# A change to a kernel

A Trainium2 kernel in raw Bass. Each change is traced through the code before it is run; then its result is given, and at the end why.

## The inputs

From the reference program:

~~~python
kernel_name = 'mk_macaron_d1_jaxref_r8_61f9f3'
~~~

The reference program's inputs, by name, type and shape:

~~~text
L0_attn_hidden_states: float32 [16, 256, 256]
L0_attn_W_in: float32 [256, 1064]
L0_attn_conv_w: float32 [544, 4]
L0_attn_conv_b: float32 [544]
L0_attn_A_log: float32 [8]
L0_attn_D_skip: float32 [8]
L0_attn_dt_bias: float32 [8]
L0_attn_norm_w: float32 [512]
L0_attn_W_out: float32 [512, 256]
L0_ffn_Wg: float32 [2, 256]
L0_ffn_W0a: float32 [512, 256]
L0_ffn_b0a: float32 [512]
L0_ffn_W0b: float32 [256, 512]
L0_ffn_b0b: float32 [256]
L0_ffn_W1a: float32 [512, 256]
L0_ffn_b1a: float32 [512]
L0_ffn_W1b: float32 [256, 512]
L0_ffn_b1b: float32 [256]
~~~

## The kernel

This version passes the check below. Parts that the changes do not touch are left out, as marked.

~~~python
from contextlib import ExitStack
import concourse.bass as bass
from concourse import mybir
F32 = mybir.dt.float32
F32R = mybir.dt.float32r
ALU = mybir.AluOpType
ACT = mybir.ActivationFunctionType
P = 128
BATCH, SEQ, D = 16, 256, 256
TOKENS = BATCH * SEQ
BLOCK = 512
NBLK = TOKENS // BLOCK
TPB = BLOCK // P
SPB = BLOCK // SEQ
NTILE = TOKENS // P
KD = D // P
FF = 512
NEXP = 2
HT = NEXP * FF // P
DI = 512
NQ = DI // P
NH, HD = 8, 64
NS = 16
TAPS = 4
EPS = 1e-5
W_X, W_G, W_BC, W_DT, W_COLS = 0, DI, 2 * DI, 2 * DI + P, 2 * DI + P + NH
C_ROW = 32
# ... lines 28 to 31 left out
K_ID, K_TRI, K_SUF, K_MASK, K_NF, K_END = 0, 4 * P, 5 * P, 6 * P, 10 * P, 10 * P + 1
A_LOW, A_HIGH = 60.0, 28.7
FAST = 200.0
def macaron(nc, x, wa, wb, win, wout, params, consts, bout, out):
    ctx = ExitStack()
    with ctx:
        def sb(name, cols, dt=F32):
            return ctx.enter_context(nc.sbuf_tensor(name, [P, cols], dt))
        def sem(name):
            return ctx.enter_context(nc.semaphore(name))
        X = sb("X", NTILE * D)[:, :].rearrange("p (n d) -> p n d", d=D)
# ... lines 43 to 88 left out
        DEC = sb("DEC", 4 * NTILE * NH)
# ... lines 90 to 109 left out
        with nc.sbuf_tensor("hid_hi", [P, HT * BLOCK], F32R) as hh, nc.sbuf_tensor("hid_lo", [P, HT * BLOCK], F32R) as hl:
# ... lines 111 to 115 left out
        M = [M0, sb("M1", NH * P)]
# ... lines 117 to 123 left out
        bank = [ctx.enter_context(nc.psum_tensor(f"bank{n}", [P, 512], F32)) for n in range(8)]
# ... lines 125 to 134 left out
        def Phase(name, events):
            return {e: sem(f"{name}_{e}") for e in events}
# ... lines 137 to 142 left out
        def dve_stats(v, f, s, blk, mvs, wait):
            wait()
            for t in range(TPB):
                ins = v.bn_stats(st6[:, t, :], X[:, blk * TPB + t, :])
            ins.then_inc(f["bn"], 1)
            v.wait_ge(f["bn"], s + 1)
            v.memset(veps[:, :], EPS)
            for t in range(TPB):
                ins = v.bn_aggr(mvs[:, t, :], st6[:, t, :])
            ins.then_inc(f["mv"], 1)
            v.wait_ge(f["mv"], s + 1)
            v.tensor_tensor(veps[:, :], veps[:, :], mvs[:, :, 1], ALU.add).then_inc(f["stats"], 1)
        def pool_rstd(g, f, s, dst):
            g.wait_ge(f["stats"], s + 1)
            g.tensor_tensor(dst, veps[:, :], mhalf[:, :], ALU.pow).then_inc(f["rstd"], 1)
        def dve_apply(v, f, s, blk, mean, rs, first):
            v.wait_ge(f["rstd"], s + 1)
            if not first:
                v.wait_ge(f["xt"], 2 * s)
            for t in range(TPB):
                ins = v.tensor_scalar(xn[:, t, :], X[:, blk * TPB + t, :], mean(t), rs(t),
                                      ALU.subtract, ALU.mult)
            ins.then_inc(f["xn"], 1)
        def pe_turn(pe, f, s, first, banks=ring):
            pe.wait_ge(f["xn"], s + 1)
            for k in range(KD):
                if not first:
                    pe.wait_ge(f["xlo"], 2 * s - 1 + k)
                for t in range(TPB):
                    ins = pe.transpose(banks[k][:, t * P:(t + 1) * P], xn[:, t, k * P:(k + 1) * P], ident)
                ins.then_inc(f["xt"], 1)
        def act_hi(a, f, s, banks=ring, dst=xt_hi):
            for k in range(KD):
                a.wait_ge(f["xt"], 2 * s + k + 1)
                a.activation(dst[:, k, :], banks[k][:, :], ACT.Copy).then_inc(f["xhi"], 1)
        def dve_lo(v, f, s, banks=ring, hi=xt_hi, dst=xt_lo):
            for k in range(KD):
                v.wait_ge(f["xhi"], 2 * s + k + 1)
                v.tensor_tensor(dst[:, k, :], banks[k][:, :], hi[:, k, :].bitcast(F32),
                                ALU.subtract).then_inc(f["xlo"], 1)
        def product(pe, dst, lhs, rhs, ks):
            ks = list(ks)
            for n, k in enumerate(ks):
                pe.matmul(dst, lhs(0, k), rhs(0, k), start=(n == 0), stop=False)
                pe.matmul(dst, lhs(0, k), rhs(1, k), start=False, stop=False)
                ins = pe.matmul(dst, lhs(1, k), rhs(0, k), start=False, stop=(n == len(ks) - 1))
            return ins
# ... lines 190 to 192 left out
        def own(dt, i):
            return 2 * i - 1 if dt else i
        def pe_gate(pe, f, i, dt, first):
            s = 0 if first else own(dt, i)
            pe.wait_ge(f["xlo"], 2 * s + 2)
            if not first:
                pe.wait_ge(f["gate_read"], i)
            product(pe, gatep[0:NEXP, :], lambda a, k: wg2[a][:, k, :], lambda a, k: xt[a][:, k, :],
                    range(KD)).then_inc(f["gate_rows"], 1)
        def pe_ffn(pe, f, i, dt, first, last):
# ... lines 203 to 216 left out
            for t in range(TPB):
# ... lines 218 to 228 left out
                if t == 0:
                    if dt and not first:
                        pe_dt(pe, f, 2 * i, i - 1)
                    if not last:
                        pe_turn(pe, f, own(dt, i + 1), False)
                    elif dt:
                        pe_turn_mix(pe, 0, True)
        def pe_columns(pe, f, what, b, bank, rows, n):
            pe.wait_ge(f[what + "_sb"], b + 1)
            for t in range(TPB):
                ins = pe.matmul(bank[:, t * n:(t + 1) * n], rows[0:n, t * P:(t + 1) * P], ident[0:n, 0:n],
                                start=True, stop=True)
            ins.then_inc(f[what], 1)
        def pe_dt(pe, f, s, b, xt=xt):
            pe.wait_ge(f["xlo"], 2 * s + 2)
            pe.wait_ge(f["dt_read"], b)
            product(pe, dtp[0:NH, :], lambda a, k: wi2[a][:, k, W_DT:W_DT + NH], lambda a, k: xt[a][:, k, :],
                    range(KD)).then_inc(f["dt_rows"], 1)
        def act_rows(a, f, what, b, bank, rows, n):
            a.wait_ge(f[what + "_rows"], b + 1)
            a.activation(rows[0:n, :], bank[0:n, :], ACT.Copy).then_inc(f[what + "_sb"], 1)
        def act_ffn(a, f, i, dt, first, last):
            act_rows(a, f, "gate", i, gatep, gate_rows, NEXP)
            for m in range(HT):
                n = i * HT + m
                a.wait_ge(f["l1"], n + 1)
                if not (first and m < 2):
                    a.wait_ge(f["hlo"], n - 1)
                func = ACT.Gelu if m < HT // NEXP else ACT.Relu
                a.activation(hid[m % 2], l1p[m % 2][:, :], func, bias=prm[:, Q_B0 + m:Q_B0 + m + 1]).then_inc(f["act"], 1)
                a.wait_ge(f["act"], n + 1)
# ... lines 260 to 265 left out
        def dve_ffn(v, f, i, dt, first, last):
# ... lines 267 to 275 left out
            def lo(m):
                v.wait_ge(f["hhi"], i * HT + m + 1)
                v.tensor_tensor(hid_lo[:, m, :], hid[m % 2], hid_hi[:, m, :].bitcast(F32),
                                ALU.subtract).then_inc(f["hlo"], 1)
            def combine(t):
                n = i * TPB + t
                v.wait_ge(f["l2"], n + 1)
                v.wait_ge(f["xb"], n + 1)
                v.scalar_tensor_tensor(out=part[:, t % 2, :], in0=l2p[t % 2][:, 0:D], scalar=m0h[:, t:t + 1],
                                       in1=xb[:, t, :], op0=ALU.mult, op1=ALU.add).then_inc(f["half"], 1)
                v.wait_ge(f["half"], n + 1)
                v.scalar_tensor_tensor(out=X[:, i * TPB + t, :], in0=l2p[t % 2][:, D:2 * D], scalar=m1h[:, t:t + 1],
                                       in1=part[:, t % 2, :], op0=ALU.mult, op1=ALU.add).then_inc(f["comb"], 1)
# ... lines 289 to 302 left out
            if not last:
                dve_apply_own(v, f, own(dt, i + 1), i + 1)
            elif dt:
                v.wait_ge(f["xt"], 4 * i + 2)
                dve_mix_xn(v, 0, True)
            combine(0)
            if not last:
                dve_lo(v, f, own(dt, i + 1))
            elif dt:
                dve_xt_lo(v, 0)
            for t in range(1, TPB):
# ... lines 314 to 316 left out
        def dve_stats_own(v, f, s, blk, first=False):
            def there():
                if f is fa:
                    if isinstance(blk, int):
                        v.wait_ge(s_x[blk], 16)
                    else:
                        for n in range(NBLK):
                            v.wait_ge(s_x[n], 16)
                else:
                    v.wait_ge(mx["fin"], (blk + 1) * TPB if isinstance(blk, int) else NTILE)
            dve_stats(v, f, s, blk, mv, there)
        def dve_apply_own(v, f, s, blk, first=False):
            dve_apply(v, f, s, blk, lambda t: mv[:, t, 0:1], lambda t: rstd[:, t:t + 1], first)
        def dve_stats_mixer(v, f, i, s=None):
            b = i - 1
            dve_stats(v, f, 2 * i if s is None else s, b, mvm,
                      lambda: v.wait_ge(f["comb"], i * TPB))
            v.tensor_copy(mv2[:, bass.ds(b * TPB, TPB), :], mvm[:, :, :]).then_inc(f["mvkept"], 1)
        def dve_apply_mixer(v, f, s, b, first=False):
            v.wait_ge(f["mvkept"], b + 1)
            dve_apply(v, f, s, b, lambda t: mv2[:, b * TPB + t, 0:1],
                      lambda t: rstd2[:, bass.ds(b * TPB + t, 1)], first)
        def dve_dt_read(v, f, b):
            v.wait_ge(f["dt"], b + 1)
            v.tensor_copy(dt_raw[:, bass.ds(b * TPB * NH, TPB * NH)], dtp[:, 0:TPB * NH]).then_inc(f["dt_read"], 1)
# ... lines 342 to 357 left out
        def blocks(eng, step):
            step(0, True, False)
            with eng.Fori(1, NBLK - 1) as i:
                step(i, False, False)
            step(NBLK - 1, False, True)
# ... lines 363 to 367 left out
        SLOTS = ["T0", "T1", "BC", "x0", "x1", "x2", "x3", "S", "BCT", "g0", "g1", "CPT", "g2", "g3"]
        CONVS = ["BC", "x0", "x1", "x2", "x3"]
        PER = len(SLOTS) // 2
        def slot(i, what):
            j = SLOTS.index(what)
            return j % 2, i * PER + j // 2
        def fill(pe, sl, first=False):
            b, n = sl
            if not first:
                pe.wait_ge(free[b], n)
            return ring[b], full[b]
        def filled(eng, sl):
            b, n = sl
            eng.wait_ge(full[b], n + 1)
            return ring[b], free[b]
        def emptied(eng, sl):
            b, n = sl
            eng.wait_ge(free[b], n + 1)
        def pe_inproj(pe, sl, col, first=False):
            dst, done = fill(pe, sl, first)
            product(pe, dst[:, :], lambda a, k: wi2[a][:, k, col:col + P],
                    lambda a, k: xt[a][:, k, :], range(KD)).then_inc(done, 1)
        def pe_turn_mix(pe, i, first):
            pe.wait_ge(mx["xn"], i + 1)
            for k in range(KD):
                dst, done = fill(pe, slot(i, f"T{k}"), first)
                for t in range(TPB):
                    ins = pe.transpose(dst[:, t * P:(t + 1) * P], xn[:, t, k * P:(k + 1) * P], ident)
                ins.then_inc(done, 1)
        def pe_conv_in(pe, i, n):
            if n == 0:
                for k in range(KD):
                    emptied(pe, slot(i, f"T{k}"))
            pe_inproj(pe, slot(i, CONVS[n]), W_X + (n - 1) * P if n else W_BC)
        def pe_decay(pe, i, c, first):
            for half in range(2):
                if c == 0 and half == 0:
                    pe.wait_ge(mx["dec"], i + 1)
                if not (first and c == 0):
                    pe.wait_ge(mx["scan"], (i * TPB + c) * 2 + half - 1)
                for h in range(4):
                    ins = pe.transpose(decp[half][:, h * P:(h + 1) * P],
                                       dec_b[:, 0, c, 4 * half + h:4 * half + h + 1].broadcast_to([P, P]), ident)
                ins.then_inc(mx["decp"], 1)
        def pe_px(pe, i, c, first):
            if c == 0:
                pe.wait_ge(mx["silu"], (i + 1) * NQ)
            if not (first and c == 0):
                pe.wait_ge(mx["xdt"], i * TPB + c)
            for q in range(NQ):
                ins = pe.transpose(pxp[:, q * P:(q + 1) * P], xs[:, q, c * P:(c + 1) * P], ident)
            ins.then_inc(mx["px"], 1)
        def pe_state(pe, i, s, first):
            c = 2 * s
            pe.wait_ge(mx["xdt"], i * TPB + c + 1)
            if s == 0:
                pe.wait_ge(mx["bwcp"], i + 1)
            if not (first and s == 0):
                pe.wait_ge(mx["hst"], i * SPB + s)
            pe.matmul(hp[:, :], bw[:, s * P:(s + 1) * P], xdt[c % 2], start=True, stop=True).then_inc(mx["hp"], 1)
# ... lines 428 to 447 left out
        def pe_out(pe, n, b, first=False):
            if not first:
                pe.wait_ge(mx["fin"], n)
            pe.wait_ge(mx["ssq"], n + 1)
            pe.matmul(op[:, D:D + 1], ssq[b][:, :], ones[:, :], start=True, stop=True)
            pe.wait_ge(mx["ylo"], n + 1)
            product(pe, op[:, 0:D], lambda a, k: y2[a][b][:, k * P:(k + 1) * P],
                    lambda a, k: wo2[a][:, k, :], range(NQ)).then_inc(mx["op"], 1)
        def pe_mix(pe, i, first, last):
            n0 = i * TPB
            dst, done = fill(pe, slot(i, "S"))
            dst_t, done_t = fill(pe, slot(i, "BCT"))
# ... lines 460 to 464 left out
            for c in range(TPB):
                src = ct if c % 2 else bt
                ins = pe.transpose(dst_t[:, c * NS:(c + 1) * NS], src[0:NS, c * P:(c + 1) * P], ident[0:NS, 0:NS])
            ins.then_inc(done_t, 1)
# ... lines 469 to 481 left out
            for c in range(TPB):
# ... lines 483 to 487 left out
                if c == 0:
                    for q in range(2, NQ):
                        pe_inproj(pe, slot(i, f"g{q}"), W_G + q * P)
                    if not last:
                        pe_turn_mix(pe, i + 1, False)
                elif c < 3 and not last:
                    pe_conv_in(pe, i + 1, 2 * c - 1)
                pe_y(pe, i, c, first)
                if 0 < c < 3 and not last:
                    pe_conv_in(pe, i + 1, 2 * c)
                if not (first and c == 0):
                    pe_out(pe, n0 + c - 1, (c - 1) % 2, first and c == 1)
                if c == 0 and not last:
                    pe_conv_in(pe, i + 1, 0)
# ... lines 502 to 505 left out
            if last:
                pe.wait_ge(mx["ysum"], NTILE)
                pe_gate(pe, fb, 0, False, True)
                pe_out(pe, n0 + TPB - 1, 1)
        def conv_rows(n):
            return slice(0, C_ROW + NS) if n == 0 else slice(0, P)
        def tap_count(i, n, back):
            return i * 5 * 3 + (n // 2 * 6 + (back - 1) * 2 + n % 2 + 1 if n < 4 else 12 + back)
        def act_raw(a, i, n, first):
            src, done = filled(a, slot(i, CONVS[n]))
            r = conv_rows(n)
            if not first:
                if n == 0:
                    a.wait_ge(mx["bcsilu"], i)
                else:
                    a.wait_ge(mx["silu"], (i - 1) * NQ + n)
            cw = Q_CW + n * TAPS
            a.activation(raw[n][r, :], src[r, :], ACT.Copy)
            a.activation(acc[n][r, :], src[r, :], ACT.Identity, bias=prm[r, Q_CB + n:Q_CB + n + 1],
                         scale=prm[r, cw + 3:cw + 4]).then_inc(done, 1)
        def dve_tap(v, i, n, back):
            if back == 1:
                emptied(v, slot(i, CONVS[n]))
            else:
                v.wait_ge(mx["tap"], tap_count(i, n, back - 1))
            r = conv_rows(n)
            rows = raw[n][r, :].rearrange("p (s t) -> p s t", s=SPB)
            accs = acc[n][r, :].rearrange("p (s t) -> p s t", s=SPB)
            w = Q_CW + n * TAPS + 3 - back
            v.scalar_tensor_tensor(out=accs[:, :, back:], in0=rows[:, :, 0:SEQ - back], scalar=prm[r, w:w + 1],
                                   in1=accs[:, :, back:], op0=ALU.mult, op1=ALU.add).then_inc(mx["tap"], 1)
        def act_silu_bc(a, i, first):
            a.wait_ge(mx["tap"], tap_count(i, 0, 3))
            if not first:
                b, n = slot(i - 1, "BCT")
                a.wait_ge(full[b], n + 1)
            a.activation(bt[0:NS, :], acc[0][0:NS, :], ACT.Silu)
            a.activation(ct[0:NS, :], acc[0][C_ROW:C_ROW + NS, :], ACT.Silu).then_inc(mx["bcsilu"], 1)
        def act_silu_x(a, i, q, first):
            a.wait_ge(mx["tap"], tap_count(i, 1 + q, 3))
            if not first:
                if q == 0:
                    a.wait_ge(mx["px"], i * TPB)
                a.wait_ge(mx["xd"], (i - 1) * NQ + q + 1)
            a.activation(xs[:, q, :], acc[1 + q], ACT.Silu).then_inc(mx["silu"], 1)
        def act_xd(a, i, q, first):
            if not first and q == 0:
                a.wait_ge(mx["ysum"], i * TPB)
            a.wait_ge(mx["silu"], i * NQ + q + 1)
            a.activation(xd[:, q, :], xs[:, q, :], ACT.Copy, scale=prm[:, Q_DS + q:Q_DS + q + 1]).then_inc(mx["xd"], 1)
        def act_gate(a, i, q, first):
            src, done = filled(a, slot(i, f"g{q}"))
            if not first and q == 0:
                a.wait_ge(mx["yg"], i * TPB)
            a.activation(gs[:, q, :], src[:, :], ACT.Silu).then_inc(done, 1)
        def act_copy(a, i, what, dst, cols, wait):
            src, done = filled(a, slot(i, what))
            wait()
            a.activation(dst, src[:, 0:cols], ACT.Copy).then_inc(done, 1)
        def act_out(a, i, c, first):
            n = i * TPB + c
            if not (first and c < 2):
                a.wait_ge(mx["ssq"], n - 1)
            a.wait_ge(mx["yg"], n + 1)
            a.activation(sq[c % 2][:, :], yg[c % 2][:, :], ACT.Square).then_inc(mx["sq"], 1)
            if not (first and c < 2):
                a.wait_ge(mx["op"], n - 1)
            a.activation(y_hi[c % 2], yg[c % 2][:, :], ACT.Copy).then_inc(mx["yhi"], 1)
        def act_xt_hi(a, i, first):
            for k in range(KD):
                src, _ = filled(a, slot(i, f"T{k}"))
                if k == 0 and not first:
                    b, n = slot(i - 1, "g3")
                    a.wait_ge(full[b], n + 1)
                a.activation(xt_hi[:, k, :], src[:, :], ACT.Copy).then_inc(mx["xhi"], 1)
        def dve_xt_lo(v, i):
            for k in range(KD):
                v.wait_ge(mx["xhi"], 2 * i + k + 1)
                b, _ = slot(i, f"T{k}")
                v.tensor_tensor(xt_lo[:, k, :], ring[b][:, :], xt_hi[:, k, :].bitcast(F32),
                                ALU.subtract).then_inc(free[b], 1)
        def act_ahead(a, i, c, first):
            if c == 0:
                act_xt_hi(a, i, first)
                act_raw(a, i, 0, first)
            elif c == 1:
                act_raw(a, i, 1, first)
                act_raw(a, i, 2, first)
            elif c == 2:
                act_silu_bc(a, i, first)
                act_raw(a, i, 3, first)
                act_raw(a, i, 4, first)
            else:
                for q in range(NQ):
                    act_silu_x(a, i, q, first)
        def act_mix(a, i, first, last):
            def scores_free():
                if not first:
                    for half in range(2):
                        a.wait_ge(mm[half], i * TPB)
            act_copy(a, i, "S", scores[:, :], BLOCK, scores_free)
            def bct_free():
                if not first:
                    a.wait_ge(mx["bwcp"], i)
            act_copy(a, i, "BCT", bct[:, :], TPB * NS, bct_free)
            act_gate(a, i, 0, first)
            act_gate(a, i, 1, first)
            if first:
                act_tail(a)
            def cpt_free():
                if not first:
                    a.wait_ge(mx["yp"], i * TPB)
            act_copy(a, i, "CPT", cpt[:, :], SPB * P, cpt_free)
            for q in range(NQ):
                act_xd(a, i, q, first)
            act_gate(a, i, 2, first)
            act_gate(a, i, 3, first)
            for c in range(TPB):
                if c % 2 == 0 and not last:
                    act_ahead(a, i + 1, c, False)
                act_out(a, i, c, first)
                if c % 2 and not last:
                    act_ahead(a, i + 1, c, False)
                if c == 1 and last:
                    act_hi(a, fb, 0)
        def dve_scan_half(v, i, c, half, first):
            n = (i * TPB + c) * 2 + half
            v.wait_ge(mx["decp"], n + 1)
            if not (first and c == 0):
                v.wait_ge(mm[half], i * TPB + c)
            v.tensor_tensor_scan(decay[half][:, :], decp[half][:, :], ident4, 0.0,
                                 ALU.mult, ALU.add).then_inc(mx["scan"], 1)
        def matrix(eng, i, c, half, first):
            n = i * TPB + c
            if c == 0:
                emptied(eng, slot(i, "S"))
            if not (first and c < 2):
                eng.wait_ge(mx["yp"], n - 1)
            eng.wait_ge(mx["scan"], 2 * n + half + 1)
            eng.tensor_tensor(M[c % 2][:, half * 4 * P:(half + 1) * 4 * P].rearrange("p (h t) -> p h t", h=4),
                              decay[half][:, :].rearrange("p (h t) -> p h t", h=4),
                              scores[:, c * P:(c + 1) * P].unsqueeze(1).broadcast_to([P, 4, P]),
                              ALU.mult).then_inc(mm[half], 1)
        def dve_xdt(v, i, c, first):
            n = i * TPB + c
            v.wait_ge(mx["px"], n + 1)
            if not (first and c < 2):
                v.wait_ge(mx["yp"], n - 1)
            v.tensor_tensor(xdt[c % 2].rearrange("p (h d) -> p h d", h=NH),
                            pxp[:, :].rearrange("p (h d) -> p h d", h=NH),
                            dec_b[:, 1, c, :].unsqueeze(2).broadcast_to([P, NH, HD]), ALU.mult).then_inc(mx["xdt"], 1)
        def dve_scaled_bc(v, i, first):
            emptied(v, slot(i, "BCT"))
            if not first:
                v.wait_ge(mx["hp"], i * SPB)
            for s in range(SPB):
                for dst, c, kind in ((bw, 2 * s, 3), (cp, 2 * s + 1, 2)):
                    ins = v.tensor_tensor(dst[:, s * P:(s + 1) * P].rearrange("p (h n) -> p h n", h=NH),
                                          bct[:, c * NS:(c + 1) * NS].unsqueeze(1).broadcast_to([P, NH, NS]),
                                          dec_b[:, kind, c, :].unsqueeze(2).broadcast_to([P, NH, NS]), ALU.mult)
            ins.then_inc(mx["bwcp"], 1)
        def dve_state(v, i, s, first):
            v.wait_ge(mx["hp"], i * SPB + s + 1)
            if not (first and s == 0):
                v.wait_ge(mx["yp"], i * TPB + 2 * s)
            v.tensor_tensor(hst[:, :], hp[:, :], cst[:, K_MASK:K_MASK + DI], ALU.mult).then_inc(mx["hst"], 1)
        def dve_y(v, i, c, first):
            n = i * TPB + c
            if c == 0:
                v.wait_ge(mx["xd"], (i + 1) * NQ)
            if not (first and c < 2):
                v.wait_ge(mx["sq"], n - 1)
                v.wait_ge(mx["yhi"], n - 1)
                v.wait_ge(mx["ylo"], n - 1)
            v.wait_ge(mx["yp"], n + 1)
            here = slice(c * P, (c + 1) * P)
            y4 = yg[c % 2][:, :].rearrange("p (q t) -> p q t", q=NQ)
            v.tensor_tensor(y4, yp[:, :].rearrange("p (q t) -> p q t", q=NQ), xd[:, :, here],
                            ALU.add).then_inc(mx["ysum"], 1)
            v.wait_ge(mx["ysum"], n + 1)
            if c == 0:
                emptied(v, slot(i, "g3"))
            v.tensor_tensor(y4, y4, gs[:, :, here], ALU.mult).then_inc(mx["yg"], 1)
        def dve_mean_square(v, n, first=False):
            if not first:
                v.wait_ge(mx["yr"], n)
            v.wait_ge(mx["op"], n + 1)
            v.tensor_scalar(yv[:, :], op[:, D:D + 1], 1.0 / DI, EPS, ALU.mult, ALU.add).then_inc(mx["yv"], 1)
        def dve_final(v, n):
            v.wait_ge(mx["yr"], n + 1)
            v.scalar_tensor_tensor(out=X[:, n, :], in0=op[:, 0:D], scalar=yr[:, :], in1=X[:, n, :],
                                   op0=ALU.mult, op1=ALU.add).then_inc(mx["fin"], 1)
        def pool_rms(g, n, first=False):
            if not first:
                g.wait_ge(mx["fin"], n)
            g.wait_ge(mx["yv"], n + 1)
            g.tensor_tensor(yr[:, :], yv[:, :], mhalf[:, 0:1], ALU.pow).then_inc(mx["yr"], 1)
        def pool_out(g, i, c, first):
            n, b = i * TPB + c, c % 2
            g.wait_ge(mx["sq"], n + 1)
            g.tensor_tensor(sq[b][:, 0:2 * P], sq[b][:, 0:2 * P], sq[b][:, 2 * P:4 * P], ALU.add).then_inc(mx["ssq0"], 1)
            if not (first and c < 2):
                g.wait_ge(mx["op"], n - 1)
            g.wait_ge(mx["yhi"], n + 1)
            g.tensor_tensor(y_lo[b], yg[b][:, :], y_hi[b].bitcast(F32), ALU.subtract).then_inc(mx["ylo"], 1)
            g.wait_ge(mx["ssq0"], n + 1)
            g.tensor_tensor(ssq[b][:, :], sq[b][:, 0:P], sq[b][:, P:2 * P], ALU.add).then_inc(mx["ssq"], 1)
        def pool_mix(g, i, first, last):
            n0 = i * TPB
            matrix(g, i, 0, 1, first)
            if last:
                pool_rstd(g, fb, 0, rstd[:, :])
            for c in range(TPB):
                if c + 1 < TPB:
                    matrix(g, i, c + 1, 1, first)
                if c == 0 and not first:
                    pool_rms(g, n0 - 1)
                pool_out(g, i, c, first)
                if c:
                    pool_rms(g, n0 + c - 1, first and c == 1)
            if last:
                pool_rms(g, n0 + 3)
        def dve_dec(v, i, first):
            if not first:
                v.wait_ge(mx["bwcp"], i)
                v.wait_ge(mx["decp"], i * TPB * 2)
            v.tensor_copy(dec[:, :].rearrange("p (k n) -> p k n", k=4),
                          dec4[:, :, bass.ds(i * TPB * NH, TPB * NH)]).then_inc(mx["dec"], 1)
            v.wait_ge(mx["dec"], i + 1)
        def dve_mix_xn(v, i, first):
            if not first:
                filled(v, slot(i - 1, "T1"))
            for t in range(TPB):
                ins = v.tensor_scalar(xn[:, t, :], X[:, i * TPB + t, :], mv2[:, i * TPB + t, 0:1],
                                      rstd2[:, bass.ds(i * TPB + t, 1)], ALU.subtract, ALU.mult)
            ins.then_inc(mx["xn"], 1)
        def dve_mix(v, i, first, last):
            n0 = i * TPB
            dve_dec(v, i, first)
            dve_scan_half(v, i, 0, 0, first)
            dve_scan_half(v, i, 0, 1, first)
            dve_scaled_bc(v, i, first)
            dve_xdt(v, i, 0, first)
            matrix(v, i, 0, 0, first)
            if not last:
                dve_mix_xn(v, i + 1, False)
            else:
                dve_stats_own(v, fb, 0, 0)
            for c in range(TPB):
                if c + 1 < TPB:
                    dve_xdt(v, i, c + 1, first)
                    dve_scan_half(v, i, c + 1, 0, first)
                    dve_scan_half(v, i, c + 1, 1, first)
                if c == 1 and not first:
                    dve_final(v, n0 - 1)
                if c % 2 == 0:
                    dve_state(v, i, c // 2, first)
                if c + 1 < TPB:
                    matrix(v, i, c + 1, 0, first)
                if c == 0 and not last:
                    dve_xt_lo(v, i + 1)
                dve_y(v, i, c, first)
                if c == 0 and not first:
                    dve_mean_square(v, n0 - 1)
                if c:
                    tiles = ((0, 1), (2, 3), (4,))[c - 1]
                    for back in range(1, TAPS):
                        if not last:
                            for tile in tiles:
                                dve_tap(v, i + 1, tile, back)
                        if back == 1:
                            dve_mean_square(v, n0 + c - 1, first and c == 1)
                        elif back == 2:
                            dve_final(v, n0 + c - 1)
                if c == 0 and last:
                    filled(v, slot(i, "T1"))
                    dve_apply_own(v, fb, 0, 0, True)
                if c == 2 and last:
                    dve_lo(v, fb, 0)
            if last:
                dve_mean_square(v, n0 + 3)
                dve_final(v, n0 + 3)
        tail = Phase("dt", ("v", "av", "e", "u", "ln", "um1", "z", "den", "rec", "q", "q2", "ez", "dt0", "dt",
                            "clip", "eA", "a1", "a2", "a3", "a", "dA", "cum", "P", "done"))
        NA = NTILE * NH
        tmp = [stage[:, 2 * NQ * BLOCK + n * NA:2 * NQ * BLOCK + (n + 1) * NA] for n in range(8)]
        t_v, t_a, t_e, t_u, t_l, t_z, t_r, t_q = tmp
        dt_all, dA_all = dec4[:, 1, :], dec4[:, 0, :]
        def per_head(col):
            return eA[:, col * NH:(col + 1) * NH].unsqueeze(1).broadcast_to([P, NTILE, NH])
        def by_head(ap):
            return ap.rearrange("p (n h) -> p n h", h=NH)
        def dve_tail(v):
            def step(ins, s):
                ins.then_inc(s, 1)
                v.wait_ge(s, 1)
            v.wait_ge(fa["dt_read"], NBLK)
            step(v.tensor_tensor(by_head(t_v), by_head(dt_raw[:, :]),
                                 prm[:, Q_DTB:Q_DTB + NH].unsqueeze(1).broadcast_to([P, NTILE, NH]), ALU.add), tail["v"])
            step(v.scalar_tensor_tensor(out=t_a, in0=t_v, scalar=-1.0, in1=t_v, op0=ALU.mult, op1=ALU.max), tail["av"])
            v.tensor_scalar(eA[:, 0:NH], prm[:, Q_AL:Q_AL + NH], A_LOW, None, ALU.min)
            step(v.tensor_scalar(eA[:, NH:2 * NH], prm[:, Q_AL:Q_AL + NH], A_LOW, 0.0, ALU.subtract, ALU.max), tail["clip"])
            v.tensor_scalar(eA[:, NH:2 * NH], eA[:, NH:2 * NH], A_HIGH, None, ALU.min).then_inc(tail["clip"], 1)
            v.wait_ge(tail["e"], 1)
            step(v.tensor_scalar(t_u, t_e, 1.0, None, ALU.add), tail["u"])
            step(v.tensor_scalar(t_r, t_u, 1.0, None, ALU.subtract), tail["um1"])
            step(v.tensor_scalar(t_z, t_r, 0.0, None, ALU.is_equal), tail["z"])
            step(v.tensor_tensor(t_r, t_r, t_z, ALU.add), tail["den"])
            step(v.reciprocal(t_r, t_r), tail["rec"])
            v.wait_ge(tail["ln"], 1)
            step(v.tensor_tensor(t_q, t_l, t_e, ALU.mult), tail["q"])
            step(v.tensor_tensor(t_q, t_q, t_r, ALU.mult), tail["q2"])
            step(v.tensor_tensor(t_z, t_z, t_e, ALU.mult), tail["ez"])
            step(v.tensor_tensor(t_q, t_q, t_z, ALU.add), tail["dt0"])
            step(v.scalar_tensor_tensor(out=dt_all, in0=t_v, scalar=0.0, in1=t_q, op0=ALU.max, op1=ALU.add), tail["dt"])
            v.wait_ge(tail["eA"], 1)
            step(v.tensor_tensor(by_head(t_a), by_head(dt_all), per_head(2), ALU.mult), tail["a1"])
            step(v.tensor_scalar(t_a, t_a, FAST, None, ALU.min), tail["a2"])
            step(v.tensor_tensor(by_head(t_a), by_head(t_a), per_head(3), ALU.mult), tail["a3"])
            step(v.tensor_scalar(t_a, t_a, FAST, None, ALU.min), tail["a"])
            v.wait_ge(tail["dA"], 1)
            v.tensor_scalar(dA_all, t_u, cst[:, K_NF:K_NF + 1], None, ALU.mult).then_inc(tail["done"], 1)
            v.wait_ge(tail["P"], 2)
            v.wait_ge(tail["done"], 1)
        def act_tail(a):
            a.wait_ge(tail["av"], 1)
            a.activation(t_e, t_a, ACT.Exp, scale=-1.0).then_inc(tail["e"], 1)
            a.wait_ge(tail["clip"], 2)
            a.activation(eA[:, 2 * NH:4 * NH], eA[:, 0:2 * NH], ACT.Exp).then_inc(tail["eA"], 1)
            a.wait_ge(tail["u"], 1)
            a.activation(t_l, t_u, ACT.Ln).then_inc(tail["ln"], 1)
            a.wait_ge(tail["a"], 1)
            a.wait_ge(tail["um1"], 1)
            a.activation(t_u, t_a, ACT.Exp, scale=-1.0).then_inc(tail["dA"], 1)
            a.wait_ge(tail["cum"], 1)
            a.activation(dec4[:, 2, :], yp[:, 0:NA], ACT.Exp, scale=-1.0).then_inc(tail["P"], 1)
            a.activation(dec4[:, 3, :], yp[:, NA:2 * NA], ACT.Exp, scale=-1.0).then_inc(tail["P"], 1)
        def pe_tail(pe):
            pe.wait_ge(tail["a"], 1)
            pe.matmul(yp[:, 0:NA], cst[:, K_TRI:K_TRI + P], t_a, start=True, stop=True)
            pe.matmul(yp[:, NA:2 * NA], cst[:, K_SUF:K_SUF + P], t_a, start=True, stop=True).then_inc(tail["cum"], 1)
        block = ctx.enter_context(nc.Block())
        @block.sync
        def _(sp):
            xv = x.rearrange("(i t p) d -> i p t d", t=TPB, p=P)
            ov = out.rearrange("(i t p) d -> i p t d", t=TPB, p=P)
            sp.dma_start(X[:, 0:TPB, :], xv[0]).then_inc(s_x[0], 16)
            sp.dma_start(prm[:, :], params).then_inc(s_prm, 16)
            sp.dma_start(cst[:, 0:P], consts[:, 0:P]).then_inc(s_id, 16)
            for k in range(KD):
                half = slice(k * HT * P, (k + 1) * HT * P)
                sp.dma_start(st_wa[:, half], wa[:, half]).then_inc(s_wa, 16)
            sp.dma_start(X[:, TPB:2 * TPB, :], xv[1]).then_inc(s_x[1], 16)
            sp.dma_start(st_wb, wb).then_inc(s_wb, 16)
            sp.dma_start(bo[:, :], bout).then_inc(s_bo, 16)
            sp.dma_start(st_wi, win).then_inc(s_wi, 16)
            sp.dma_start(cst[:, P:K_END], consts[:, P:K_END]).then_inc(s_cst, 16)
            sp.dma_start(st_wo, wout).then_inc(s_wo, 16)
            for n in range(2, NBLK):
                sp.dma_start(X[:, n * TPB:(n + 1) * TPB, :], xv[n]).then_inc(s_x[n], 16)
            with sp.Fori(0, NBLK) as i:
                sp.wait_ge(fb["comb"], i * TPB + TPB)
                sp.dma_start(ov[i], X[:, bass.ds(i * TPB, TPB), :]).then_inc(s_out, 16)
            sp.wait_ge(s_out, 16 * NBLK)
        @block.gpsimd
        def _(g):
            g.memset(mhalf[:, :], -0.5).then_inc(s_const, 1)
            g.memset(ones[:, :], 1.0).then_inc(s_const, 1)
            g.wait_ge(s_const, 2)
            pool_rstd(g, fa, 0, rstd[:, :])
            g.wait_ge(s_bo, 16)
            g.tensor_tensor(bo[:, 0:D], bo[:, 0:D], bo[:, D:2 * D], ALU.subtract).then_inc(bias_half, 1)
            g.wait_ge(bias_half, 1)
            g.tensor_scalar(bo[:, D:2 * D], bo[:, D:2 * D], 0.5, None, ALU.mult).then_inc(bias_half, 1)
            g.wait_ge(s_wo, 16)
            g.wait_ge(s_prm, 16)
            for q in range(NQ):
                ins = g.tensor_scalar(st_wo[:, q * D:(q + 1) * D], st_wo[:, q * D:(q + 1) * D],
                                      prm[:, Q_NW + q:Q_NW + q + 1], None, ALU.mult)
            ins.then_inc(w_scaled, 1)
            g.wait_ge(bias_half, 2)
            blocks(g, lambda i, first, last: pool_ffn(g, fa, i, True, first, last))
            pool_rstd(g, fa, 2 * NBLK - 1, rstd2[:, (NBLK - 1) * TPB:NTILE])
            blocks(g, lambda i, first, last: pool_mix(g, i, first, last))
            blocks(g, lambda i, first, last: pool_ffn(g, fb, i, False, first, last))
        @block.scalar
        def _(a):
            a.wait_ge(s_prm, 16)
            a.activation(wg_hi.rearrange("p k n -> p (k n)"), prm[:, Q_WG:Q_WG + KD * 2], ACT.Copy).then_inc(w_hi, 1)
            for k in range(KD):
                a.wait_ge(s_wa, 32)
                a.activation(wa_hi[:, k, :], st_wa[:, k * HT * P:(k + 1) * HT * P], ACT.Copy).then_inc(w_hi, 1)
                a.wait_ge(fa["xt"], k + 1)
                a.activation(xt_hi[:, k, :], ring[k][:, :], ACT.Copy).then_inc(fa["xhi"], 1)
            def hi(dst, src):
                a.activation(dst.rearrange("p k n -> p (k n)"), src, ACT.Copy).then_inc(w_hi, 1)
            a.wait_ge(s_wb, 16)
            hi(wb_hi, st_wb)
            a.wait_ge(s_wi, 16)
            hi(wi_hi, st_wi)
            act_ffn(a, fa, 0, True, True, False)
            a.wait_ge(w_scaled, 1)
            hi(wo_hi, st_wo)
            with a.Fori(1, NBLK - 1) as i:
                act_ffn(a, fa, i, True, False, False)
            act_ffn(a, fa, NBLK - 1, True, False, True)
            act_xt_hi(a, 0, True)
            act_raw(a, 0, 0, True)
            act_raw(a, 0, 1, True)
            act_raw(a, 0, 2, True)
            act_raw(a, 0, 3, True)
            act_hi(a, fa, 2 * NBLK - 1, l1p, xt_last[0])
            act_rows(a, fa, "dt", NBLK - 1, dtp, dt_rows, NH)
            act_raw(a, 0, 4, True)
            act_silu_bc(a, 0, True)
            for q in range(NQ):
                act_silu_x(a, 0, q, True)
            blocks(a, lambda i, first, last: act_mix(a, i, first, last))
            blocks(a, lambda i, first, last: act_ffn(a, fb, i, False, first, last))
        @block.vector
        def _(v):
            dve_stats_own(v, fa, 0, 0)
            v.wait_ge(s_prm, 16)
            v.wait_ge(w_hi, 1)
            v.tensor_tensor(wg_lo.rearrange("p k n -> p (k n)"), prm[:, Q_WG:Q_WG + KD * 2],
                            wg_hi.rearrange("p k n -> p (k n)").bitcast(F32), ALU.subtract).then_inc(w_lo, 1)
            dve_apply_own(v, fa, 0, 0, True)
            for k in range(KD):
                v.wait_ge(w_hi, k + 2)
                v.tensor_tensor(wa_lo[:, k, :], st_wa[:, k * HT * P:(k + 1) * HT * P], wa_hi[:, k, :].bitcast(F32),
                                ALU.subtract).then_inc(w_lo, 1)
                v.wait_ge(fa["xhi"], k + 1)
                v.tensor_tensor(xt_lo[:, k, :], ring[k][:, :], xt_hi[:, k, :].bitcast(F32),
                                ALU.subtract).then_inc(fa["xlo"], 1)
            def lo(dst, hi, src, n):
                v.wait_ge(w_hi, n)
                v.tensor_tensor(dst.rearrange("p k n -> p (k n)"), src,
                                hi.rearrange("p k n -> p (k n)").bitcast(F32), ALU.subtract).then_inc(w_lo, 1)
            lo(wb_lo, wb_hi, st_wb, 4)
            lo(wi_lo, wi_hi, st_wi, 5)
            dve_ffn(v, fa, 0, True, True, False)
            lo(wo_lo, wo_hi, st_wo, 6)
            with v.Fori(1, NBLK - 1) as i:
                dve_ffn(v, fa, i, True, False, False)
            dve_ffn(v, fa, NBLK - 1, True, False, True)
            dve_stats_mixer(v, fa, NBLK, 2 * NBLK - 1)
            for back in range(1, TAPS):
                dve_tap(v, 0, 0, back)
                dve_tap(v, 0, 1, back)
            filled(v, slot(0, "T1"))
            dve_apply_mixer(v, fa, 2 * NBLK - 1, NBLK - 1)
            dve_tap(v, 0, 2, 1)
            dve_tap(v, 0, 3, 1)
            dve_tap(v, 0, 2, 2)
            dve_lo(v, fa, 2 * NBLK - 1, l1p, *xt_last)
            dve_tap(v, 0, 3, 2)
            dve_tap(v, 0, 2, 3)
            dve_tap(v, 0, 3, 3)
            for back in range(1, TAPS):
                dve_tap(v, 0, 4, back)
            dve_dt_read(v, fa, NBLK - 1)
            dve_tail(v)
            blocks(v, lambda i, first, last: dve_mix(v, i, first, last))
            blocks(v, lambda i, first, last: dve_ffn(v, fb, i, False, first, last))
        @block.tensor
        def _(pe):
            pe.wait_ge(s_id, 16)
            pe_turn(pe, fa, 0, True)
            pe.wait_ge(w_lo, 3)
            pe_ffn(pe, fa, 0, True, True, False)
            pe.wait_ge(w_lo, 6)
            with pe.Fori(1, NBLK - 1) as i:
                pe_ffn(pe, fa, i, True, False, False)
# ... lines 979 to 990 left out
def kernel(**inputs):
# ... lines 992 to 996 left out
    def tiles(w, k):
        return np.ascontiguousarray(w.reshape(k, P, -1).transpose(1, 0, 2).reshape(P, -1))
    def rows(v):
        return np.broadcast_to(v.reshape(1, -1), (P, v.size))
# ... lines 1001 to 1015 left out
    for n in range(5):
        for at, lo, hi in ([(0, DI, DI + NS), (C_ROW, DI + NS, DI + 2 * NS)] if n == 0 else
                           [(0, (n - 1) * P, n * P)]):
            prm[at:at + hi - lo, Q_CW + n * TAPS:Q_CW + (n + 1) * TAPS] = cw[lo:hi]
# ... lines 1020 to 1026 left out
    cst[:, K_ID:K_ID + 4 * P] = np.tile(np.eye(P, dtype=f), (1, 4))
# ... lines 1028 to 1034 left out
    args = [nc.dram_tensor(f"in_{n}", v.shape, F32, kind="ExternalInput").ap() for n, v in arrays.items()]
    out = nc.dram_tensor("out_0", (TOKENS, D), F32, kind="ExternalOutput").ap()
# ... lines 1037 to 1040 left out
~~~

## The check

Each version is built for the chip and then run in the instruction-level simulator with its race detector on. The run must end, and the outputs must be finite and agree with the reference within bounds. A version can fail by a data race, a semaphore race, a deadlock, NaN or inf, wrong values, a read of memory that it has not written, or a refusal by the build. The simulator fills memory that was never written with NaN and refuses most reads of bytes that still belong to an earlier tile.

## Change 1, to the kernel above

~~~diff
--- before.py
+++ after.py
@@ -704,6 +704,8 @@
             n, b = i * TPB + c, c % 2
             g.wait_ge(mx["sq"], n + 1)
             g.tensor_tensor(sq[b][:, 0:2 * P], sq[b][:, 0:2 * P], sq[b][:, 2 * P:4 * P], ALU.add).then_inc(mx["ssq0"], 1)
+            if c:
+                pool_rms(g, n - 1, first and c == 1)
             if not (first and c < 2):
                 g.wait_ge(mx["op"], n - 1)
             g.wait_ge(mx["yhi"], n + 1)
@@ -721,8 +723,6 @@
                 if c == 0 and not first:
                     pool_rms(g, n0 - 1)
                 pool_out(g, i, c, first)
-                if c:
-                    pool_rms(g, n0 + c - 1, first and c == 1)
             if last:
                 pool_rms(g, n0 + 3)
         def dve_dec(v, i, first):
@@ -744,6 +744,8 @@
             dve_dec(v, i, first)
             dve_scan_half(v, i, 0, 0, first)
             dve_scan_half(v, i, 0, 1, first)
+            if not first:
+                dve_final(v, n0 - 2)
             dve_scaled_bc(v, i, first)
             dve_xdt(v, i, 0, first)
             matrix(v, i, 0, 0, first)
@@ -773,9 +775,9 @@
                         if not last:
                             for tile in tiles:
                                 dve_tap(v, i + 1, tile, back)
-                        if back == 1:
+                        if back == (1 if c < 3 else 2):
                             dve_mean_square(v, n0 + c - 1, first and c == 1)
-                        elif back == 2:
+                        elif back == 2 and (c < 3 or last):
                             dve_final(v, n0 + c - 1)
                 if c == 0 and last:
                     filled(v, slot(i, "T1"))
~~~

### Trace

1. The diff, in order:
- `pool_out`: for `c >= 1`, `pool_rms(g, n - 1, ...)` now sits between the `ssq0` add and `y_lo`. It touches `yr`, `yv` and counts `fin`, `yv`, `yr`.
- `pool_mix`: the later `pool_rms(g, n0 + c - 1, ...)` is removed.
- `dve_mix`, head: `dve_final(v, n0 - 2)` is added for blocks after the first. It touches `X`, bank `op`, `yr`, and counts `yr`, `fin`.
- `dve_mix`, tap loop: the tests placing `dve_mean_square` and `dve_final` change for `c == 3`.

2. First hunk. Can Pool block on something that needs its own later `ylo`? At c=1 of block 0, n=1, `pool_rms(g, 0, True)` waits `yv >= 1`. `dve_mean_square(0)` waits `op >= 1`; `pe_out(0)` waits `ssq >= 1` and `ylo >= 1`, both from `pool_out` at c=0. DVE reaches it after `dve_y(1)`, whose `ylo` wait is skipped while first and c<2. For c=3, n=3, `dve_y` waits `ylo >= 2`, given at c=1. The next `matrix(..., c + 1, 1)` is issued before `pool_out`, so `mm[1]` is not held back. No cycle here.

3. Does the moved call leave `yr` unprotected? `pool_rms(n-1)` waits `fin >= n-1` unless first, so the previous `dve_final` has read `yr`. The wait travels with the call. For c=3 of block 0 it waits `fin >= 2`, supplied by `dve_final(1)` at c=2. Pool tensor operands are SBUF as before.

4. Second hunk removes no other wait; each n0+c-1 for c=1..3 still gets one `yr` increment. n0-1 and the last n0+3 keep theirs.

5. Third hunk, middle block i=1, n0=4: `dve_final(v, 2)` waits `yr >= 3`. That comes from `pool_rms(2)` in block 0 c=3, after `yv >= 3` from block 0's `dve_mean_square(2)`. Is `op` still intact? `pe_out(3)` waits `fin >= 3` before rewriting it, and that is the increment `dve_final(2)` makes. `pe_out(3)` stands after `pe_y` at c=0 of block 1. The two DVE scans ahead of the new call need `decp` and `mm`, neither tied to `fin` 3. Part of `pe_mix` is left out, so its exact spot for `pe_decay` is not claimed. `dve_mean_square(3)` at c=0 then waits `yr >= 3` and `op >= 4`, and `dve_final(3)` follows at c=1. The order of finals is 2, 3, 4, as the counts require.

6. Fourth hunk, loop by hand with `back` in 1, 2, 3.
- c=1 or 2: back=1 takes mean square, back=2 fails the first test (2 != 1) and takes `dve_final`. Unchanged.
- c=3, not last: back=1 neither; back=2 mean square; back=3 neither. Its final is done by step 5's call.
- c=3, last: is the final covered by `elif back == 2 and (c < 3 or last)`? At back=2 the first test `back == (1 if c < 3 else 2)` is already true, so the `elif` is not evaluated. At back=1 and 3 it asks for back 2 and is false. Hence no `dve_final(v, n0 + 2)` in the last block, and no following block makes up for it.

7. Last block numbers: TOKENS=4096, NBLK=8, n0=28, NTILE=32. Finals executed through c=3 are 0..29, so `fin` = 30. `dve_mean_square(30)` runs and Pool's `pool_rms(30)` waits `fin >= 30`, which is met, giving `yr` = 31.

8. After the loop DVE calls `dve_mean_square(v, 31)`: `yr >= 31` passes, then `op >= 32`. PE ends with `pe_out(pe, 31, 1)`, whose first line is `pe.wait_ge(mx["fin"], 31)`. `fin` is 30, and the next increment, `dve_final(31)`, stands on DVE behind the `op` wait. Pool's closing `pool_rms(g, 31)` also waits `fin >= 31`. PE waits on DVE, DVE on PE, Pool on DVE.

9. Could something printed raise `fin` otherwise? The only `then_inc(mx["fin"], 1)` is in `dve_final`. The output queue waits on `fb["comb"]`, which cannot complete either, since DVE enters the `fb` blocks only after `dve_mix`.

10. Weighing: blocks 0 to 6 keep balanced counts, and the moved Pool call and deferred final are ordered. The missing `dve_final(30)` stops the last block on every schedule, before wrong values could reach the output. The forecast is a hang between PE and DVE on `fin` and `op`.

Verdict before the run: it deadlocks (chance of passing: 2 in 100).

### Result

The version deadlocked.

~~~text
DeadlockException: Deadlock detected!
simulate(): machine quiescent with 21 timeline(s) still parked — deadlock:
  core 0 I-1113: parked on SemWait { wait: SyncWait { sync_type: semaphore, id: 164, ant_name: Some("ffn2_l1"), wait_mode: sem_ge_imm, wait_value: Some(1), wait_reg: None }, receive_overhead_ns: 8 }
  core 0 I-2483: parked on SemWait { wait: SyncWait { sync_type: semaphore, id: 206, ant_name: Some("mix_op"), wait_mode: sem_ge_imm, wait_value: Some(32), wait_reg: None }, receive_overhead_ns: 7 }
[cut]
~~~

## Trying a fix

Step 6 found it: no `dve_final(30)` in the last block. The `mix_op` wait for 32 is `dve_mean_square(31)`, as in step 8; the `ffn2_l1` wait for 1 is the scalar engine's next phase, downstream. The message is cut. The missing final belongs at `back == 3`.

~~~diff
--- before.py
+++ after.py
@@ -778,5 +778,5 @@
                         if back == (1 if c < 3 else 2):
                             dve_mean_square(v, n0 + c - 1, first and c == 1)
-                        elif back == 2 and (c < 3 or last):
+                        elif back == (2 if c < 3 else 3) and (c < 3 or last):
                             dve_final(v, n0 + c - 1)
                 if c == 0 and last:
~~~

In the last block `dve_final(30)` now follows `dve_mean_square(30)`, takes `fin` to 31 and releases `pe_out(31)`. Its wait for `yr` 31 is met by the moved `pool_rms(30)`, which needs only `yv` 31 and `fin` 30. Earlier blocks are unchanged, with finals still in ascending order. The remaining risk is an order in the left-out lines of `pe_mix` that the head call in later blocks disturbs; the deadlock at `mix_op` 32 makes that unlikely. Chance of passing: 91 in 100.

The patched version passed the check.

The pass confirms that the missing `fin` increment was the fault; the patch cures it and gives up no part of the change. The patched version was not run on a chip. The forecast's "needs only `yv` 31 and `fin` 30" is false: `pool_rms(30)` also stands behind `pool_out`'s wait for `sq` 32. Tying the `ffn2` name to the feed-forward after the mixer rests on left-out lines. No run tested a hunk alone.

## Why change 1 failed

The deciding rule is the code's own: a wait for a count needs every increment up to that count to be issued. Before the change, `elif back == 2` issued one final for each of `c` 1 to 3 in every block, the last included, which protected the count. A chip would hang too, since the missing instruction is absent from the program, and the Trainium skill's page "Debugging Trainium Hangs" lists unsatisfiable semaphore waits as a cause.

The trace in hindsight. The forecast before the run was right. Step 6 decided it by evaluating the `if` before the `elif` at back 2, and steps 7 and 8 carried the counts to the unmet wait on `op`. Step 9 covers printed lines alone for the increments of `fin`, and step 5 leaves the place of `pe_decay` open because part of `pe_mix` is left out. The pass of the patched version, which keeps the moved Pool call and the deferred final, supports steps 2 to 5 in the simulator.

To carry over. When a counted operation is moved between branches or deferred to a later block, tabulate every trip, the last block included, and check that the increments still issued, wherever they now stand, reach every count that is waited for, and that none of them stands behind the wait that needs it.
